# Earlier first-image load, reordered masked-spectrum evacuation on ScalarE and VectorE, and two layer-1 split chunks moved into the conv3 loop

A Trainium2 kernel in raw Bass, reviewed for correctness before it was run.

## The reference

~~~python
import numpy as np
import jax
import jax.numpy as jnp
def _softmax(x, axis=-1):
    return jax.nn.softmax(x, axis=axis)
def _gelu(x):
    return jax.nn.gelu(x, approximate=True)
def _silu(x):
    return jax.nn.silu(x)
def _sigmoid(x):
    return jax.nn.sigmoid(x)
def _layernorm(x, axis=-1, eps=1e-5):
    m = jnp.mean(x, axis=axis, keepdims=True)
    v = jnp.var(x, axis=axis, keepdims=True)
    return (x - m) / jnp.sqrt(v + eps)
def _scatter_add(tgt, idx, src, axis=0):
    return tgt.at[idx].add(src)
def _segment_sum(src, seg, n):
    return jax.ops.segment_sum(src, seg, n)
kernel_name = 'mk_conv_preact_d4_conv_nchw64_45350d'
def setup_inputs(seed: int = 0):
    np.random.seed(seed)
    _w = jnp.asarray
    def _rec_inputs():
        import jax
        import jax.numpy as jnp
        _gk = jax.random.key(seed)
        x = -8.268e-05 + 0.9999 * jax.random.normal(jax.random.fold_in(_gk, 1), (32, 64, 112, 112), jnp.float32)
        return x
    x = _rec_inputs()
    def _L0_conv_setup():
        import jax, jax.numpy as jnp
        import numpy as np
        import math
        B, C_IN, C_OUT, H, W = (64, 64, 64, 112, 112)
        A_MAX, T = (3, 8)
        def _spiral_offsets(c_in, a_max, t):
            offs = []
            for c in range(c_in):
                if a_max == 0:
                    dh, dw = (0, 0)
                else:
                    if 0 <= c < c_in / 2:
                        ac = math.floor(2 * a_max / c_in * c)
                    else:
                        ac = math.floor(2 * a_max - 2 * a_max / c_in * c)
                    angle = c * 2 * math.pi / t
                    dh = round(ac * math.cos(angle))
                    dw = round(ac * math.sin(angle))
                offs.append((dh, dw))
            return np.asarray(offs, dtype=np.int32)
        key = jax.random.key(seed)
        kx, kw = jax.random.split(key)
        x = jax.random.normal(kx, (B, C_IN, H, W), dtype=jnp.float32)
        weight = jax.random.normal(kw, (C_IN, C_OUT), dtype=jnp.float32)
        bias = jnp.zeros((C_OUT,), dtype=jnp.float32)
        offsets = jnp.asarray(_spiral_offsets(C_IN, A_MAX, T))
        return {'x': x, 'weight': weight, 'bias': bias, 'offsets': offsets}
    _L0_conv_all = _L0_conv_setup()
    _L0_conv_in = {k: v for k, v in _L0_conv_all.items() if k in ('weight', 'bias', 'offsets', )}
    del _L0_conv_all
    def _L1_conv_setup():
        import jax, jax.numpy as jnp
        import numpy as np
        from jax import lax
        STRIDE = 1
        PAD = 1
        key = jax.random.key(seed)
        k1, k2 = jax.random.split(key)
        X = jax.random.normal(k1, (16, 64, 256, 256), dtype=jnp.float32)
        K = jax.random.normal(k2, (3, 3), dtype=jnp.float32)
        return {'X': X, 'K': K}
    _L1_conv_all = _L1_conv_setup()
    _L1_conv_in = {k: v for k, v in _L1_conv_all.items() if k in ('K', )}
    del _L1_conv_all
    def _L2_conv_setup():
        import jax, jax.numpy as jnp
        import numpy as np
        from jax import lax
        EPS = 1e-05
        def _conv3x3(x, w, b):
            y = lax.conv_general_dilated(x, w, window_strides=(1, 1), padding='SAME', dimension_numbers=('NCHW', 'OIHW', 'NCHW'))
            return y + b[None, :, None, None]
        def _bn(x, g, be, m, v):
            inv = g / jnp.sqrt(v + EPS)
            return x * inv[None, :, None, None] + (be - m * inv)[None, :, None, None]
        def _haar_edge(x):
            B, C, H, W = x.shape
            xr = x.reshape(B, C, H // 2, 2, W // 2, 2)
            a = xr[:, :, :, 0, :, 0]
            b = xr[:, :, :, 0, :, 1]
            c = xr[:, :, :, 1, :, 0]
            d = xr[:, :, :, 1, :, 1]
            return (3.0 * a - b - c - d) * 0.5
        key = jax.random.key(seed)
        ks = jax.random.split(key, 4)
        B, C, H, W = (8, 64, 256, 256)
        x = jax.random.normal(ks[0], (B, C, H, W), dtype=jnp.float32)
        w1 = jax.random.normal(ks[1], (C, C, 3, 3), dtype=jnp.float32) * 0.05
        w2 = jax.random.normal(ks[2], (C, C, 3, 3), dtype=jnp.float32) * 0.05
        a_prelu = jnp.full((1,), 0.25, dtype=jnp.float32)
        zeros = jnp.zeros((C,), dtype=jnp.float32)
        ones = jnp.ones((C,), dtype=jnp.float32)
        return {'x': x, 'w1': w1, 'b1': zeros, 'g1': ones, 'be1': zeros, 'm1': zeros, 'v1': ones, 'a_prelu': a_prelu, 'w2': w2, 'b2': zeros, 'g2': ones, 'be2': zeros, 'm2': zeros, 'v2': ones}
    _L2_conv_all = _L2_conv_setup()
    _L2_conv_in = {k: v for k, v in _L2_conv_all.items() if k in ('w1', 'b1', 'g1', 'be1', 'm1', 'v1', 'a_prelu', 'w2', 'b2', 'g2', 'be2', 'm2', 'v2', )}
    del _L2_conv_all
    def _L3_conv_setup():
        import jax, jax.numpy as jnp
        import numpy as np
        MASK_RADIUS = 30.0
        def _fft_mask(height, width, mode):
            cht, cwt = (height // 2, width // 2)
            fy, fx = jnp.meshgrid(jnp.arange(height), jnp.arange(width // 2 + 1), indexing='ij')
            dist = jnp.sqrt((fx - cwt).astype(jnp.float32) ** 2 + (fy - cht).astype(jnp.float32) ** 2)
            if mode == 'high':
                return (dist > MASK_RADIUS).astype(jnp.float32)
            return (dist <= MASK_RADIUS).astype(jnp.float32)
        key = jax.random.key(seed)
        k1, k2, k3 = jax.random.split(key, 3)
        B, Cin, Cout, H, W, K = (4, 64, 64, 128, 128, 3)
        x = jax.random.normal(k1, (B, Cin, H, W), dtype=jnp.float32)
        weight = jax.random.normal(k2, (Cout, Cin, K, K), dtype=jnp.float32) * 0.1
        bias = jax.random.normal(k3, (Cout,), dtype=jnp.float32) * 0.1
        return {'x': x, 'weight': weight, 'bias': bias}
    _L3_conv_all = _L3_conv_setup()
    _L3_conv_in = {k: v for k, v in _L3_conv_all.items() if k in ('weight', 'bias', )}
    del _L3_conv_all
    return {
        "x": x,
        "L0_conv_weight": _L0_conv_in["weight"],
        "L0_conv_bias": _L0_conv_in["bias"],
        "L0_conv_offsets": _L0_conv_in["offsets"],
        "L1_conv_K": _L1_conv_in["K"],
        "L2_conv_w1": _L2_conv_in["w1"],
        "L2_conv_b1": _L2_conv_in["b1"],
        "L2_conv_g1": _L2_conv_in["g1"],
        "L2_conv_be1": _L2_conv_in["be1"],
        "L2_conv_m1": _L2_conv_in["m1"],
        "L2_conv_v1": _L2_conv_in["v1"],
        "L2_conv_a_prelu": _L2_conv_in["a_prelu"],
        "L2_conv_w2": _L2_conv_in["w2"],
        "L2_conv_b2": _L2_conv_in["b2"],
        "L2_conv_g2": _L2_conv_in["g2"],
        "L2_conv_be2": _L2_conv_in["be2"],
        "L2_conv_m2": _L2_conv_in["m2"],
        "L2_conv_v2": _L2_conv_in["v2"],
        "L3_conv_weight": _L3_conv_in["weight"],
        "L3_conv_bias": _L3_conv_in["bias"],
    }
def reference(x, L0_conv_weight, L0_conv_bias, L0_conv_offsets, L1_conv_K, L2_conv_w1, L2_conv_b1, L2_conv_g1, L2_conv_be1, L2_conv_m1, L2_conv_v1, L2_conv_a_prelu, L2_conv_w2, L2_conv_b2, L2_conv_g2, L2_conv_be2, L2_conv_m2, L2_conv_v2, L3_conv_weight, L3_conv_bias):
    import jax
    import jax.numpy as jnp
    def _L0_conv_ref(x, weight, bias, offsets):
        import jax, jax.numpy as jnp
        import numpy as np
        import math
        B, C_IN, C_OUT, H, W = (64, 64, 64, 112, 112)
        A_MAX, T = (3, 8)
        def _spiral_offsets(c_in, a_max, t):
            offs = []
            for c in range(c_in):
                if a_max == 0:
                    dh, dw = (0, 0)
                else:
                    if 0 <= c < c_in / 2:
                        ac = math.floor(2 * a_max / c_in * c)
                    else:
                        ac = math.floor(2 * a_max - 2 * a_max / c_in * c)
                    angle = c * 2 * math.pi / t
                    dh = round(ac * math.cos(angle))
                    dw = round(ac * math.sin(angle))
                offs.append((dh, dw))
            return np.asarray(offs, dtype=np.int32)
        P = A_MAX
        b, c, h, w = x.shape
        x_padded = jnp.pad(x, ((0, 0), (0, 0), (P, P), (P, P)))
        h_idx = (P + offsets[:, 0])[:, None] + jnp.arange(h)[None, :]
        w_idx = (P + offsets[:, 1])[:, None] + jnp.arange(w)[None, :]
        c_idx = jnp.arange(c)
        sampled = x_padded[:, c_idx[:, None, None], h_idx[:, :, None], w_idx[:, None, :]]
        out = jnp.einsum('bchw,co->bohw', sampled, weight) + bias[None, :, None, None]
        return out
    def _L1_conv_ref(X, K):
        import jax, jax.numpy as jnp
        import numpy as np
        from jax import lax
        STRIDE = 1
        PAD = 1
        B, C, H, W = X.shape
        x = X.reshape(B * C, 1, H, W)
        k = K[None, None, :, :]
        out = lax.conv_general_dilated(x, k, window_strides=(STRIDE, STRIDE), padding=[(PAD, PAD), (PAD, PAD)], dimension_numbers=('NCHW', 'OIHW', 'NCHW'))
        Ho, Wo = (out.shape[2], out.shape[3])
        return out.reshape(B, C, Ho, Wo)
    def _L2_conv_ref(x, w1, b1, g1, be1, m1, v1, a_prelu, w2, b2, g2, be2, m2, v2):
        import jax, jax.numpy as jnp
        import numpy as np
        from jax import lax
        EPS = 1e-05
        def _conv3x3(x, w, b):
            y = lax.conv_general_dilated(x, w, window_strides=(1, 1), padding='SAME', dimension_numbers=('NCHW', 'OIHW', 'NCHW'))
            return y + b[None, :, None, None]
        def _bn(x, g, be, m, v):
            inv = g / jnp.sqrt(v + EPS)
            return x * inv[None, :, None, None] + (be - m * inv)[None, :, None, None]
        def _haar_edge(x):
            B, C, H, W = x.shape
            xr = x.reshape(B, C, H // 2, 2, W // 2, 2)
            a = xr[:, :, :, 0, :, 0]
            b = xr[:, :, :, 0, :, 1]
            c = xr[:, :, :, 1, :, 0]
            d = xr[:, :, :, 1, :, 1]
            return (3.0 * a - b - c - d) * 0.5
        edge = _haar_edge(x)
        edge = jax.image.resize(edge, x.shape, method='bilinear')
        h = _bn(_conv3x3(x, w1, b1), g1, be1, m1, v1)
        h = jnp.where(h > 0, h, a_prelu[0] * h)
        h = _bn(_conv3x3(h, w2, b2), g2, be2, m2, v2)
        return x + h + edge
    def _L3_conv_ref(x, weight, bias):
        import jax, jax.numpy as jnp
        import numpy as np
        MASK_RADIUS = 30.0
        def _fft_mask(height, width, mode):
            cht, cwt = (height // 2, width // 2)
            fy, fx = jnp.meshgrid(jnp.arange(height), jnp.arange(width // 2 + 1), indexing='ij')
            dist = jnp.sqrt((fx - cwt).astype(jnp.float32) ** 2 + (fy - cht).astype(jnp.float32) ** 2)
            if mode == 'high':
                return (dist > MASK_RADIUS).astype(jnp.float32)
            return (dist <= MASK_RADIUS).astype(jnp.float32)
        B, Cin, H, W = x.shape
        x = x.astype(jnp.float32)
        fft_x = jnp.fft.rfft2(x)
        fft_x = jnp.fft.fftshift(fft_x, axes=(-2, -1))
        kernel_fft = jnp.fft.rfft2(weight, s=(H, W))
        mask = _fft_mask(H, W, 'high')
        fft_x = fft_x * mask
        fft_out = jnp.einsum('bihw,oihw->bohw', fft_x, kernel_fft)
        out = jnp.fft.irfft2(fft_out, s=(H, W))
        return out + bias[None, :, None, None]
    def _gn(v, G=32, eps=1e-5):
        B_, C_, H_, W_ = v.shape
        g = v.reshape(B_, G, C_ // G, H_, W_)
        m = jnp.mean(g, axis=(2, 3, 4), keepdims=True)
        s = jnp.var(g, axis=(2, 3, 4), keepdims=True)
        return ((g - m) / jnp.sqrt(s + eps)).reshape(v.shape)
    def _ln_c(v, eps=1e-6):
        m = jnp.mean(v, axis=1, keepdims=True)
        s = jnp.var(v, axis=1, keepdims=True)
        return (v - m) / jnp.sqrt(s + eps)
    def _ln_t(v, eps=1e-5):
        m = jnp.mean(v, axis=-1, keepdims=True)
        s = jnp.var(v, axis=-1, keepdims=True)
        return (v - m) / jnp.sqrt(s + eps)
    def _to_tokens(v):
        B_, C_, H_, W_ = v.shape
        return v.reshape(B_, C_, H_ * W_).transpose(0, 2, 1)
    def _from_tokens(t, like):
        B_, C_, H_, W_ = like.shape
        return t.transpose(0, 2, 1).reshape(B_, C_, H_, W_)
    x = x + _L0_conv_ref(_gn(x), L0_conv_weight, L0_conv_bias, L0_conv_offsets)
    x = x + _L1_conv_ref(_gn(x), L1_conv_K)
    x = x + _L2_conv_ref(_gn(x), L2_conv_w1, L2_conv_b1, L2_conv_g1, L2_conv_be1, L2_conv_m1, L2_conv_v1, L2_conv_a_prelu, L2_conv_w2, L2_conv_b2, L2_conv_g2, L2_conv_be2, L2_conv_m2, L2_conv_v2)
    x = x + _L3_conv_ref(_gn(x), L3_conv_weight, L3_conv_bias)
    return x
_drawn_inputs = setup_inputs
def setup_inputs(seed=0):
    import zlib
    import numpy as np
    out = dict(_drawn_inputs(seed))
    spreads = {'L0_conv_bias': (0.0, 0.8),
     'L2_conv_b1': (0.0, 0.8),
     'L2_conv_g1': (1.0, 0.6),
     'L2_conv_be1': (0.0, 0.8),
     'L2_conv_m1': (0.0, 0.692),
     'L2_conv_v1': (1.0, 0.6),
     'L2_conv_b2': (0.0, 0.8),
     'L2_conv_g2': (1.0, 0.6),
     'L2_conv_be2': (0.0, 0.8),
     'L2_conv_m2': (0.0, 0.683),
     'L2_conv_v2': (1.0, 0.6)}
    factors = {'L3_conv_bias': 5.824}
    for name, (base, spread) in spreads.items():
        noise = np.random.default_rng([zlib.crc32(name.encode()), seed]).standard_normal(out[name].shape)
        drawn = base * np.exp(spread * noise) if base else spread * noise
        out[name] = jnp.asarray(drawn.astype(out[name].dtype))
    for name, factor in factors.items():
        out[name] = (out[name] * factor).astype(out[name].dtype)
    return out
~~~

## The kernel before

This version passed the check below.

Parts that the change does not touch are left out, as marked.

~~~python
from contextlib import ExitStack
import numpy as np
import concourse.bass as bass
from concourse import mybir
from concourse.alu_op_type import AluOpType as ALU
F32, F16, I32 = mybir.dt.float32, mybir.dt.float16, mybir.dt.int32
ACT = mybir.ActivationFunctionType
N, C, H, W = 32, 64, 112, 112
HALF = H // 2
HALF1 = HALF + 1
R = 4
NB = R * W
K0 = HALF // R
K1 = K0 + 1
PADS = 4
PITCH = W + PADS
ROW = 2 * PITCH
REACH = 3
SHIFTED = H + 2 * REACH
GUARD = 8
YROW = 2 * (W + 2)
YROWS = H + 4
UNITS = 7
U = 2 * R
EARLY = 4
PLANES = 4
STEPS = C // PLANES + 3
FFTS = C // PLANES
MASKED = 61
EPS = 1e-5
WSCALE = 256.0
KSCALE = 16.0
W2SCALE = 64.0
FFT_AT = 3
L0_AT = 4
X_AT = 2
GN1_AT = 8
L0_WITH = 4
SETUP_V = 21
MSCALE = 8.0
# ... lines 41 to 49 left out
def build(nc, x, offsets, w0, k1, delta, w1, w2, w3, params, average, edge, edge_ends, spectrum,
          mask, out):
    ctx = ExitStack()
    with ctx:
        def sb(name, shape, dt):
            return ctx.enter_context(nc.sbuf_tensor(name, shape, dt))
        def sem(name):
            return ctx.enter_context(nc.semaphore(name))
        shifted = nc.dram_tensor("shifted", (GUARD + C * SHIFTED * ROW + GUARD,), F16, kind="Internal").ap()
        rows3 = nc.dram_tensor("rows3", (C, H + 2, ROW), F16, kind="Internal").ap()
        rowsy = nc.dram_tensor("rowsy", (C, YROWS, YROW), F16, kind="Internal").ap()
        X = sb("X", [128, HALF, W], F32)
        FRONT = PADS
        A = sb("A", [128, FRONT + (HALF + 2) * ROW], F16)
# ... lines 64 to 72 left out
        Y = sb("Y", [128, 2, U + 2, YROW], F16)
# ... lines 74 to 80 left out
        MK = sb("MK", [128, 6 * 128], F32)
        M1 = sb("M1", [128, 6 * 128], F32)
        M3 = sb("M3", [128, 6 * 128], F32)
        FK = sb("FK", [128, 6 * 128], F32)
# ... lines 85 to 90 left out
        ED = sb("ED", [128, 6, 128], F16)
        EE = sb("EE", [128, 8, 128], F16)
        SP = sb("SP", [H, 4, 2, W], F16)
        MA = sb("MA", [H, MASKED], F32)
        AV = sb("AV", [128, 128], F32)
        PR = sb("PR", [128, 16], F32)
        GN = sb("GN", [128, 4, 16], F32)
        ST = [sb(f"ST{q}", [128, K1 + 1, 6], F32) for q in range(4)]
        OFFI = sb("OFFI", [1, 2 * C], I32)
        OFF = sb("OFF", [1, C], I32)
        OFFB = sb("OFFB", [1, 2 * C], I32)
        PS = [ctx.enter_context(nc.psum_tensor(f"PS{k}", [128, 512], F32)) for k in range(8)]
        CB = 3
        PSS, PF = PS[3], PS[4:8]
        BIAS0, G1, BE1, MM1, V1, B1, G2, BE2, MM2, V2, B2, BIAS3, ALPHA = range(13)
        PC = sb("PC", [128, 16], F32)
# ... lines 107 to 109 left out
        ASIZE = FRONT + (HALF + 2) * ROW
# ... lines 111 to 131 left out
        BN = [14, 14, 16, 16]
# ... lines 133 to 136 left out
        RS = [2, 2, 7, 2]
        hi = [sem(f"hi{q}") for q in range(4)]
        lo = [sem(f"lo{q}") for q in range(4)]
        TC = [K0, K0, K1, K1]
# ... lines 141 to 155 left out
        c3_mm, c3_ev, c3_add = sem("c3_mm"), sem("c3_ev"), sem("c3_add")
        f_mm = [sem(f"f_mm{s}") for s in range(4)]
        f_hi = [sem(f"f_hi{s}") for s in range(4)]
        f_lo = [sem(f"f_lo{s}") for s in range(4)]
        f_mask = sem("f_mask")
        y_wrap = sem("y_wrap")
        SLOT_UNITS = [4, 3]
        EDGES = 8
        def edges_with(k):
            return {K0 - 2: (UNITS - 2,), K0 - 1: (UNITS - 1, UNITS)}.get(k, (k // 2 - 1,) if k % 2 == 1 and k >= 3 else ())
        def due(i, per, n):
            return i * per + n
        def gather(eng, offset_reg, channels):
            for c in channels:
                eng.reg_load(offset_reg, OFF[0:1, c:c + 1])
                first = eng.snap(offset_reg, min_val=GUARD - REACH, max_val=GUARD + 2 * REACH * ROW + REACH)
                plane = shifted[bass.ds(first + c * SHIFTED * ROW, H * ROW)].rearrange("(j q e) -> q j e", q=2, e=ROW)
                eng.dma_start(bass.AP(A, c * ASIZE + FRONT + ROW, [[C * ASIZE, 2], [ROW, HALF], [1, ROW]]), plane)\
                   .then_inc(gathered[c // 16], 16)
        def program(iteration, tail):
            def run(eng):
                iteration(eng, 0, 0, back=False, front=True)
                with eng.Fori(1, N - 2, 2) as i:
                    iteration(eng, i, 1, back=True, front=True)
                    iteration(eng, i + 1, 0, back=True, front=True)
                iteration(eng, N - 1, 1, back=True, front=False)
                tail(eng, N - 1, 1)
            return run
        zero_planes = at(Hb, ASIZE, [[1, REACH * ROW]], 0, pn=C)
        block = ctx.enter_context(nc.Block())
        @block.sync
        def _(eng):
            consts = [(M0[:, :], w0), (MK[:, :], k1), (M1[:, :], w1), (M3[:, :], w3), (FK[:, :], w2),
                      (D1[:, :], delta), (PR[:, 0:13], params), (AV[:, :], average), (ED[:, :, :], edge),
                      (EE[:, :, :], edge_ends), (SP[:, :, :, :], spectrum), (MA[:, :], mask)]
            eng.dma_start(OFFI[:, :], offsets).then_inc(offs_in, 16)
            for dst, src in consts:
                eng.dma_start(dst, src).then_inc(const_in, 16)
            eng.wait_ge(zeroed, 4)
            for r0 in (0, REACH + H):
                eng.dma_start(bass.AP(shifted.tensor, GUARD + r0 * ROW, [[SHIFTED * ROW, C], [1, REACH * ROW]]),
                              zero_planes).then_inc(guards_out, 16)
            for off in (0, GUARD + C * SHIFTED * ROW):
                eng.dma_start(bass.AP(shifted.tensor, off, [[GUARD, 1], [1, GUARD]]),
                              at(Hb, ASIZE, [[1, GUARD]], 0, pn=1)).then_inc(guards_out, 16)
            offset_reg = eng.alloc_register("spatial_offset_even")
            def load_x(n, u):
                j0 = U * u
                for par in range(2):
                    src = x[n, :, :, :] if isinstance(n, int) else x[bass.ds(n, 1), :, :, :].rearrange("o c h w -> (o c) h w")
                    src = src.rearrange("c (j q) w -> q c j w", q=2)[par][:, j0:j0 + U, :]
                    eng.dma_start(X[par * C:(par + 1) * C, j0:j0 + U, :], src).then_inc(x_in[u], 16)
            def store_t0(n, u):
                eng.wait_ge(lo[0], due(n, TC[0], 2 * u + 2))
                for par in range(2):
                    dst = bass.AP(shifted.tensor, GUARD + (REACH + 2 * U * u + par) * ROW,
                                  [[SHIFTED * ROW, C], [2 * ROW, U], [1, ROW]])
                    eng.dma_start(dst, stage[par * C:(par + 1) * C, u % 2, 0:U, :]).then_inc(st0_out[u % 2], 16)
            def load_planes(b, j):
                if 2 * j - 2 > 0:
                    eng.wait_ge(f_mm[0], due(b, FFTS, 2 * j - 2))
                eng.dma_start(planes[:, j % 2, :, :],
                              rows3[8 * j:8 * j + 8, 1:H + 1, :].rearrange("c h e -> h c e"))\
                   .then_inc(planes_in[j % 2], 16)
            def store_y(b, g):
                eng.wait_ge(y_wrap, due(b, FFTS, g + 1))
                src = ystage[:, g % 2, :, :, :].rearrange("h c p e -> h c (p e)")
                dst = rowsy[PLANES * g:PLANES * (g + 1), :, :].rearrange("c h e -> h c e")
                eng.dma_start(dst[3:H + 3], src).then_inc(y_out[g % 2], 16)
                eng.dma_start(dst[0:3], src[H - 3:H]).then_inc(y_out[g % 2], 16)
                eng.dma_start(dst[H + 3:H + 4], src[0:1]).then_inc(y_out[g % 2], 16)
            def store_t3(i, u):
                eng.wait_ge(lo[3], due(i, TC[3], min(2 * u + 2, K1) if u < UNITS - 1 else K1))
                s0, n = unit(u)
                for par in range(2):
                    dst = bass.AP(rows3.tensor, (2 * s0 + (1 - par)) * ROW, [[(H + 2) * ROW, C], [2 * ROW, n], [1, ROW]])
                    eng.dma_start(dst, stage[par * C:(par + 1) * C, u % 2, 0:n, :]).then_inc(st3_out[u % 2], 16)
            def store_out(b, buf, u):
                eng.wait_ge(c3_add, due(b, K1, 2 * u + 2 if u < UNITS - 1 else K1))
                s0, n = unit(u)
                dst = out[b, :, :, :] if isinstance(b, int) else out[bass.ds(b, 1), :, :, :].rearrange("o c h w -> (o c) h w")
                e1 = min(s0 + n, HALF)
                stored = out_early if u < EARLY else out_late
                eng.dma_start(dst.rearrange("c (j q) w -> q c j w", q=2)[0][:, s0:e1, :],
                              X2[buf][0:C, s0:e1, :]).then_inc(stored, 16)
# ... lines 241 to 249 left out
            def spectrum_step(b, s):
                if s >= 3:
                    store_y(b, s - 3)
                if s % 2 == 1 and 2 <= s // 2 + 2 < 8:
                    load_planes(b, s // 2 + 2)
            def iteration(eng, i, buf, back, front):
                n, b = i + 1, i - 1
                for s in range(STEPS):
                    if back:
                        spectrum_step(b, s)
                    if front and X_AT <= s < X_AT + UNITS:
                        if s == X_AT:
                            eng.wait_ge(lo[1], due(i, TC[1], TC[1]))
                        load_x(n, s - X_AT)
                if front:
                    for p in range(4):
                        eng.wait_ge(gathered[p], due(i, 256, 256))
                    for u in range(UNITS):
                        store_t0(n, u)
                    front_done(n)
# ... lines 270 to 273 left out
                for k in range(K1):
                    if k == 3 and back:
                        eng.wait_ge(f_mm[0], due(b, FFTS, FFTS))
                    for c in split3_with(k):
                        if c == K1 - 1 or c % 2 == 1 and c < K1 - 2:
                            store_t3(i, min(c // 2, UNITS - 1))
                    if back and k % 2 == 1 and k >= 5 and (k - 5) // 2 < EARLY:
                        store_out(b, 1 - buf, (k - 5) // 2)
                t3_stored(i)
                load_planes(i, 0)
                load_planes(i, 1)
                if back:
                    for u in range(EARLY, UNITS):
                        store_out(b, 1 - buf, u)
            def tail(eng, b, buf):
                for s in range(STEPS):
                    spectrum_step(b, s)
                for u in range(UNITS):
                    store_out(b, buf, u)
                eng.wait_ge(out_early, 32 * EARLY * N)
                eng.wait_ge(out_late, 1 + 32 * (UNITS - EARLY) * N)
            eng.sem_inc(out_late, 1)
            for u in range(UNITS):
                load_x(0, u)
            eng.wait_ge(guards_out, 64)
            for u in range(UNITS):
                store_t0(0, u)
            front_done(0)
            eng.wait_ge(setup_v, SETUP_V)
            eng.sem_inc(a_free, 1)
            gather(eng, offset_reg, range(0, C, 2))
            program(iteration, tail)(eng)
        @block.tensor
        def _(eng):
            def products(dst, terms, opens=True):
                for t, (lhs, rhs) in enumerate(terms):
                    mm = nc.tensor.matmul(dst, lhs, rhs, start=opens and t == 0, stop=t == len(terms) - 1)
                return mm
            def three(lhs_hi, lhs_lo, rhs_hi, rhs_lo):
                return [(lhs_hi, rhs_hi), (lhs_hi, rhs_lo), (lhs_lo, rhs_hi)]
            def conv_terms(w, rhs):
                terms = []
# ... lines 316 to 329 left out
            def average(q, i, step):
                eng.wait_ge(gv[q], due(i, 6, 1 if step == 0 else 5))
                col = 2 * q + step
                src = GN[:, q, 0:1] if step == 0 else GN[:, q, 5:6]
                nc.tensor.matmul(PSS[:, col:col + 1], AV[:, :], src, start=True, stop=True).then_inc(gp[q], 1)
            def layer1(i, k):
                s0, n = chunk(k)
# ... lines 337 to 394 left out
            def spectrum_step(b, s):
                g = s
                if g < FFTS:
# ... lines 398 to 401 left out
                    for c in range(PLANES):
                        pl = planes[:, (g // 2) % 2, (g % 2) * PLANES + c, :]
                        mm = products(PF[0][0:W, c * W:(c + 1) * W],
                                      [(pl[:, 0:W], SP[:, 0, 0, :]), (pl[:, 0:W], SP[:, 0, 1, :]),
                                       (pl[:, PITCH:PITCH + W], SP[:, 0, 0, :])])
                    mm.then_inc(f_mm[0], 1)
                g = s - 1
                if 0 <= g < FFTS:
# ... lines 410 to 412 left out
                    products(PF[1][0:H, 0:NB], three(SP[:, 1, 0, :], SP[:, 1, 1, :], z1[:, g % 2, 0, :], z1[:, g % 2, 1, :]))\
                        .then_inc(f_mm[1], 1)
                g = s - 2
                if 0 <= g < FFTS:
# ... lines 417 to 419 left out
                    for c in range(PLANES):
                        mm = products(PF[2][0:H, c * W:(c + 1) * W],
                                      [(z2[:, g % 2, 0, c, :], SP[:, 2, 0, :]), (z2[:, g % 2, 0, c, :], SP[:, 2, 1, :]),
                                       (z2[:, g % 2, 1, c, :], SP[:, 2, 0, :])])
                    mm.then_inc(f_mm[2], 1)
                g = s - 3
                if 0 <= g < FFTS:
# ... lines 427 to 429 left out
                    products(PF[3][0:H, 0:NB], three(SP[:, 3, 0, :], SP[:, 3, 1, :], z3[:, g % 2, 0, :], z3[:, g % 2, 1, :]))\
                        .then_inc(f_mm[3], 1)
            def iteration(eng, i, buf, back, front):
                n, b = i + 1, i - 1
# ... lines 434 to 448 left out
                for k in range(K0):
# ... lines 450 to 452 left out
                    if back and k == 3:
                        for s in range(4):
                            eng.wait_ge(f_lo[s], due(b, FFTS * (2 if s == 1 else 1), FFTS * (2 if s == 1 else 1)))
                    for e in edges_with(k):
                        edges(i, e)
# ... lines 458 to 498 left out
        def _(eng):
            offset_reg = eng.alloc_register("spatial_offset_odd")
            def act(dst, src, **kw):
                return nc.scalar.activation(dst, src, ACT.Identity, **kw)
            def split_hi(q, i, k, src, dst):
                if k == 0:
                    eng.wait_ge(gv[q], due(i, 6, 2))
                act(dst, src, bias=GN[:, q, 2:3]).then_inc(hi[q], 1)
            def staged(k, n, part):
                u = min(k // 2, UNITS - 1)
                return stage[:, u % 2, R * k - U * u:R * k - U * u + n, part * PITCH:part * PITCH + W]
            def split0(n, k, first=False):
                u = k // 2
                if k % 2 == 0:
                    eng.wait_ge(x_in[u], due(n, 32, 32))
                if k % 2 == 0:
                    if u < 2:
# ... lines 516 to 519 left out
                split_hi(0, n, k, slots(X, R * k, R), staged(k, R, 0))
            def split1(i, k):
                split_hi(1, i, k, slots(X, R * k, R), win(A, R * k, R, 0))
            def split2(i, buf, k):
                s0, n = chunk(k)
                split_hi(2, i, k, slots(X2[buf], s0, n), win(A, s0, n, 0))
            def split3(i, buf, k, front):
                s0, n = chunk(k)
                u = min(k // 2, UNITS - 1)
                if k % 2 == 0 and k // 2 < UNITS:
                    if u < 2:
                        eng.wait_ge(st0_out[u % 2], due(i + 1 if front else i, 32 * SLOT_UNITS[u % 2], 32 * SLOT_UNITS[u % 2]))
                    else:
                        eng.wait_ge(st3_out[u % 2], due(i, 32 * SLOT_UNITS[u % 2], 32 * (u // 2)))
                split_hi(3, i, k, slots(X2[buf], s0, n), staged(k, n, 0))
            def fold(q, i, dst, src):
                eng.wait_ge(gr[q], due(i, RS[q], 2))
                act(dst, src, scale=GN[:, q, 8:9]).then_inc(fh[q], 1)
            def fold1(i):
                eng.wait_ge(fk, due(i, 3, 3))
                act(PKw[:, 0, :], FK[:, :]).then_inc(fh[1], 1)
            def layer1(i, buf, k):
                s0, n = chunk(k)
                eng.wait_ge(l1_mm, due(i, K1, k + 1))
                act(slots(X2[buf], s0, n), bank(PS[k % CB], n * W), bias=GN[:, 1, 3:4], scale=1.0 / KSCALE).then_inc(l1_ev, 1)
            def conv1(i, k):
                eng.wait_ge(c1_mm, due(i, K0, k + 1))
# ... lines 547 to 549 left out
                nc.scalar.activation(relu[:, k % 2, :], act2, ACT.Relu, bias=PC[:, BB1:BB1 + 1], scale=PC[:, S1:S1 + 1]).then_inc(c1_act, 1)
                act(leak[:, k % 2, :], act2, bias=PC[:, AB1:AB1 + 1], scale=PC[:, AS1:AS1 + 1]).then_inc(c1_act, 1)
            def conv1_hi(i, k):
                eng.wait_ge(c1_h, due(i, K0, k + 1))
                act(win(Hb, R * k, R, 0), relu[:, k % 2, :].rearrange("p (s w) -> p s w", w=W)).then_inc(c1_hi, 1)
            def edges(i, buf, e, first):
                s0, n, stride = (U * e + 1, min(U, HALF - U * e - 1), 1) if e < UNITS else (0, 2, HALF)
                if e == 0:
                    eng.wait_ge(gr[2], due(i, RS[2], RS[2]))
                eng.wait_ge(lo[2], due(i, TC[2], min(2 * e + 3, K1)))
                rows = slots(X2[buf], s0, n, stride)
                act(rows, rows, bias=GN[:, 2, 11:12], scale=GN[:, 2, 9:10]).then_inc(ed_act, 1)
                eng.wait_ge(ed_mm, due(i, EDGES, e + 1))
                if e > 0 or not first:
                    eng.wait_ge(ed_add, due(i, 3 * EDGES, max(0, 3 * e - 1)))
                p = PF[e % 4]
                act(g3[:, 0:n, :], bank(p, n * HALF, HALF), scale=GN[:, 2, 12:13]).then_inc(ed_act, 1)
                act(g1[:, 0:n, 1:HALF + 1], bank(p, n * HALF, HALF), scale=GN[:, 2, 13:14]).then_inc(ed_act, 1)
                for dst, src in ((0, 0), (HALF + 1, HALF - 1)):
                    act(g1[:, 0:n, dst:dst + 1], bass.AP(p, src, [[512, 128], [HALF, n], [1, 1]]), scale=GN[:, 2, 13:14])\
                        .then_inc(ed_act, 1)
            def conv3(b, k):
                s0, n = chunk(k)
                eng.wait_ge(c3_mm, due(b, K1, k + 1))
                if k - 1 > 0:
                    eng.wait_ge(c3_add, due(b, K1, k - 1))
                act(last_tmp[:, k % 2, 0:n * W], PS[k % CB][:, 0:n * W], bias=PR[:, BIAS3:BIAS3 + 1], scale=1.0 / WSCALE)\
                    .then_inc(c3_ev, 1)
            def spectrum_step(b, s):
                inv = 1.0 / MSCALE
                g = s
                if g < FFTS:
                    eng.wait_ge(f_mm[0], due(b, FFTS, g + 1))
                    if g - 1 > 0:
                        eng.wait_ge(f_mm[1], due(b, FFTS, g - 1))
                    act(z1[:, g % 2, 0, :], PF[0][0:W, 0:NB], scale=inv).then_inc(f_hi[0], 1)
                g = s - 1
                if 0 <= g < FFTS:
                    eng.wait_ge(f_mask, due(b, FFTS, g + 1))
                    if g - 1 > 0:
                        eng.wait_ge(f_mm[2], due(b, FFTS, g - 1))
                    act(z2[:, g % 2, 0, :, 0:MASKED], zm[:, g % 2, :, :]).then_inc(f_hi[1], 1)
                    act(z2[:, g % 2, 0, :, MASKED:W],
                        bass.AP(PF[1], MASKED, [[512, H], [W, PLANES], [1, W - MASKED]]), scale=inv).then_inc(f_hi[1], 1)
                g = s - 2
                if 0 <= g < FFTS:
                    eng.wait_ge(f_mm[2], due(b, FFTS, g + 1))
                    if g - 1 > 0:
                        eng.wait_ge(f_mm[3], due(b, FFTS, g - 1))
                    act(z3[:, g % 2, 0, :], PF[2][0:H, 0:NB], scale=inv).then_inc(f_hi[2], 1)
                g = s - 3
                if 0 <= g < FFTS:
                    eng.wait_ge(f_mm[3], due(b, FFTS, g + 1))
                    if 48 * (g // 2) > 0:
                        eng.wait_ge(y_out[g % 2], due(b, 16 * 3 * FFTS // 2, 48 * (g // 2)))
                    act(ystage[:, g % 2, :, 0, 2:W + 2], bank(PF[3], NB, W, H), scale=inv).then_inc(f_hi[3], 1)
            def load_y(b, u):
                if u == 0:
                    for p in range(2):
                        eng.wait_ge(y_out[p], due(b, 16 * 3 * FFTS // 2, 16 * 3 * FFTS // 2))
                if 2 * u - 2 > 0:
                    eng.wait_ge(c3_mm, due(b, K1, 2 * u - 2))
                s0, n = unit(u)
                for par in range(2):
                    src = bass.AP(rowsy.tensor, (2 * s0 + (1 - par)) * YROW, [[YROWS * YROW, C], [2 * YROW, n + 1], [1, YROW]])
                    eng.dma_start(Y[par * C:(par + 1) * C, u % 2, 0:n + 1, :], src).then_inc(y_in[u % 2], 16)
            def iteration(eng, i, buf, back, front):
                n, b = i + 1, i - 1
                for k in range(K1):
                    for c in range(6 + 2 * k, min(8 + 2 * k, K0)):
                        split1(i, c)
                    if back and k == U // R * EARLY:
                        eng.wait_ge(out_late, due(i - 2, 32 * (UNITS - EARLY), 32 * (UNITS - EARLY) + 1))
                    layer1(i, buf, k)
                    if back and k >= FFT_AT:
                        spectrum_step(b, k - FFT_AT)
                if back:
# ... lines 627 to 639 left out
                for k in range(K0):
# ... lines 641 to 643 left out
                    if k >= 1:
                        conv1_hi(i, k - 1)
                    if back and k < 3:
                        spectrum_step(b, STEPS - 3 + k)
                    if front and 3 <= k < 10:
                        split0(n, 2 * (k - 3), not back)
                        split0(n, 2 * (k - 3) + 1, not back)
# ... lines 651 to 653 left out
                if front:
                    fold(0, n, P0w[:, 0, :], M0[:, :])
                if back:
                    fold(3, b, P3w[:, 0, :], M3[:, :])
                if front:
                    eng.wait_ge(a_free, due(n, 1, 1))
                if back:
                    load_y(b, 0)
                    load_y(b, 1)
                if front:
                    gather(eng, offset_reg, range(1, C, 2))
                for k in range(K1):
                    if back:
                        conv3(b, k)
                        if k % 2 == 1 and k // 2 + 2 < UNITS:
                            load_y(b, k // 2 + 2)
                    if front and k == GN1_AT + 3:
                        fold1(n)
                    for c in split3_with(k):
                        split3(i, buf, c, front)
                if front:
                    for c in range(6):
                        split1(n, c)
                if back:
                    eng.wait_ge(out_early, due(b, 32 * EARLY, 32 * EARLY))
            def tail(eng, b, buf):
                for s in range(STEPS):
                    spectrum_step(b, s)
                fold(3, b, P3w[:, 0, :], M3[:, :])
                load_y(b, 0)
                load_y(b, 1)
                for k in range(K1):
                    conv3(b, k)
                    if k % 2 == 1 and k // 2 + 2 < UNITS:
                        load_y(b, k // 2 + 2)
            eng.wait_ge(const_in, 16 * 12)
            act(P2w[:, 0, :], FK[:, :], scale=W2SCALE).then_inc(setup_a, 1)
            eng.wait_ge(zeroed, 4)
            eng.wait_ge(setup_v, SETUP_V)
            for k in range(K0):
# ... lines 694 to 697 left out
            for k in range(6):
                split1(0, k)
            fold1(0)
            program(iteration, tail)(eng)
        @block.vector
        def _(eng):
            v = nc.vector
            def stats(q, i, col, src):
                v.bn_stats(ST[q][:, col, :], src).then_inc(bn[q], 1)
            def flat(t, size, s0, n, p0=0, pn=128):
                return at(t, size, [[1, n * W]], s0 * W, p0, pn)
            def stats0(q, i, k):
                stats(q, i, k, flat(X, HALF * W, R * k, R))
            def stats1(q, i, buf, j):
                size = HALF1 * W
                if j < K0:
                    s0 = R * j + 1
                    stats(q, i, j, flat(X2[buf], size, s0, min(R, HALF - s0)))
                else:
                    v.bn_stats(ST[q][0:C, K0, :], flat(X2[buf], size, 0, 1, 0, C)).then_inc(bn[q], 1)
                    v.bn_stats(ST[q][C:2 * C, K0, :], flat(X2[buf], size, HALF, 1, C, C)).then_inc(bn[q], 1)
# ... lines 719 to 733 left out
            def variance(q, i):
                eng.wait_ge(gp[q], due(i, 2, 2))
                v.tensor_scalar(GN[:, q, 6:7], PSS[:, 2 * q + 1:2 * q + 2], EPS, None, ALU.add).then_inc(gv[q], 1)
            def split_lo(q, i, k, src, dst, hi_part):
                eng.wait_ge(hi[q], due(i, TC[q], k + 1))
                v.scalar_tensor_tensor(dst, src, GN[:, q, 2:3], hi_part, op0=ALU.add, op1=ALU.subtract).then_inc(lo[q], 1)
            def staged(k, n, part):
                u = min(k // 2, UNITS - 1)
                return stage[:, u % 2, R * k - U * u:R * k - U * u + n, part * PITCH:part * PITCH + W]
            def split0(n, k):
                split_lo(0, n, k, slots(X, R * k, R), staged(k, R, 1), staged(k, R, 0))
            def split1(i, k):
                split_lo(1, i, k, slots(X, R * k, R), win(A, R * k, R, 1), win(A, R * k, R, 0))
            def split2(i, buf, k):
# ... lines 748 to 755 left out
            def split3(i, buf, k):
                s0, n = chunk(k)
                split_lo(3, i, k, slots(X2[buf], s0, n), staged(k, n, 1), staged(k, n, 0))
            def fold(q, i, dst, src, hi_part):
                eng.wait_ge(fh[q], due(i, 1, 1))
                v.scalar_tensor_tensor(dst, src, GN[:, q, 8:9], hi_part, op0=ALU.mult, op1=ALU.subtract).then_inc(fl[q], 1)
            def fold1(i):
                eng.wait_ge(gr[1], due(i, RS[1], 2))
# ... lines 764 to 784 left out
                if k == 0:
                    eng.wait_ge(ed_add, due(i, 3 * EDGES, 3 * EDGES))
                eng.wait_ge(c2_mm, due(i, K1, k + 1))
                rows = slots(X2[buf], s0, n)
                v.scalar_tensor_tensor(rows, bank(PS[k % CB], n * W), PC[:, S2:S2 + 1], rows, op0=ALU.mult, op1=ALU.add)\
                    .then_inc(c2_ev, 1)
            def spectrum_step(b, s):
                inv = 1.0 / MSCALE
                g = s
                if g < FFTS:
                    eng.wait_ge(f_hi[0], due(b, FFTS, g + 1))
                    v.scalar_tensor_tensor(z1[:, g % 2, 1, :], PF[0][0:W, 0:NB], inv, z1[:, g % 2, 0, :],
                                           op0=ALU.mult, op1=ALU.subtract).then_inc(f_lo[0], 1)
                g = s - 1
                if 0 <= g < FFTS:
                    eng.wait_ge(f_mm[1], due(b, FFTS, g + 1))
                    v.tensor_tensor(zm[:, g % 2, :, :], bass.AP(PF[1], 0, [[512, H], [W, PLANES], [1, MASKED]]),
                                    bass.AP(MA, 0, [[MASKED, H], [0, PLANES], [1, MASKED]]), ALU.mult).then_inc(f_mask, 1)
                    eng.wait_ge(f_hi[1], due(b, 2 * FFTS, 2 * g + 2))
                    v.scalar_tensor_tensor(z2[:, g % 2, 1, :, MASKED:W],
                                           bass.AP(PF[1], MASKED, [[512, H], [W, PLANES], [1, W - MASKED]]), inv,
                                           z2[:, g % 2, 0, :, MASKED:W], op0=ALU.mult, op1=ALU.subtract).then_inc(f_lo[1], 1)
                    v.tensor_tensor(z2[:, g % 2, 1, :, 0:MASKED], zm[:, g % 2, :, :], z2[:, g % 2, 0, :, 0:MASKED],
                                    ALU.subtract).then_inc(f_lo[1], 1)
                g = s - 2
                if 0 <= g < FFTS:
                    eng.wait_ge(f_hi[2], due(b, FFTS, g + 1))
                    v.scalar_tensor_tensor(z3[:, g % 2, 1, :], PF[2][0:H, 0:NB], inv, z3[:, g % 2, 0, :],
                                           op0=ALU.mult, op1=ALU.subtract).then_inc(f_lo[2], 1)
                g = s - 3
                if 0 <= g < FFTS:
                    eng.wait_ge(f_hi[3], due(b, FFTS, g + 1))
                    v.scalar_tensor_tensor(ystage[:, g % 2, :, 1, 2:W + 2], bank(PF[3], NB, W, H), inv,
                                           ystage[:, g % 2, :, 0, 2:W + 2], op0=ALU.mult, op1=ALU.subtract).then_inc(f_lo[3], 1)
            def layer0_stats(i, chunks):
                for k in chunks:
                    layer0(i, k)
                    if k >= 1:
                        eng.wait_ge(l0_ev, due(i, K0, k))
                        stats0(1, i, k - 1)
                    if k == K0 - 1:
# ... lines 826 to 828 left out
            def iteration(eng, i, buf, back, front):
                n, b = i + 1, i - 1
                for k in range(K1):
                    for c in range(6 + 2 * k, min(8 + 2 * k, K0)):
                        split1(i, c)
                    if front and k >= 8:
                        for c in range(2 * (k - 8), min(2 * (k - 8) + 2, K0)):
                            if c % 2 == 0:
                                eng.wait_ge(x_in[c // 2], due(n, 32, 32))
                            stats0(0, n, c)
                    if k >= 2:
                        eng.wait_ge(l1_ev, due(i, K1, k))
                        stats1(2, i, buf, k - 2)
                    if back and k >= FFT_AT:
                        spectrum_step(b, k - FFT_AT)
                eng.wait_ge(l1_ev, due(i, K1, K1))
# ... lines 845 to 864 left out
                for k in range(K0):
# ... lines 866 to 868 left out
                    if k >= 1:
                        conv1_lo(i, k - 1)
                    if back and k < 3:
                        spectrum_step(b, STEPS - 3 + k)
                    if front and k == 2:
                        center(0, n)
                    if front and k == 4:
                        variance(0, n)
                    if front and 3 <= k < 10:
                        split0(n, 2 * (k - 3))
                        split0(n, 2 * (k - 3) + 1)
# ... lines 880 to 889 left out
                        stats1(3, i, buf, k - 2)
                eng.wait_ge(c2_ev, due(i, K1, K1))
                stats1(3, i, buf, K0 - 1)
                stats1(3, i, buf, K0)
                aggregate(3, i)
                for k in range(K1):
                    if k == 2:
                        center(3, i)
                    if front:
                        layer0_stats(n, layer0_with(k))
                        if k == GN1_AT + 1:
                            center(1, n)
                        if k == GN1_AT + 2:
                            variance(1, n)
                        if k == GN1_AT + 3:
                            fold1(n)
                        if k == GN1_AT + 4:
                            fold1_lo(n)
                    for c in split3_with(k):
                        split3(i, buf, c)
                    if k == 2:
                        variance(3, i)
                if front:
                    for c in range(6):
                        split1(n, c)
            def tail(eng, b, buf):
                for s in range(STEPS):
                    spectrum_step(b, s)
                fold(3, b, P3w[:, 1, :], M3[:, :], P3w[:, 0, :])
            eng.wait_ge(offs_in, 16)
            eng.wait_ge(const_in, 16 * 12)
            def pc(c):
                return PC[:, c:c + 1]
            def pr(c):
                return PR[:, c:c + 1]
            for c, value in ((HALFM, -0.5), (ONE, 1.0), (KS, KSCALE), (WS, WSCALE)):
                v.memset(pc(c), value).then_inc(setup_v, 1)
            v.tensor_scalar(pc(VE1), pr(V1), EPS, None, ALU.add).then_inc(setup_v, 1)
            v.tensor_scalar(pc(VE2), pr(V2), EPS, None, ALU.add).then_inc(setup_v, 1)
            v.tensor_scalar(OFFB[:, :], OFFI[:, :], float(-REACH), float(REACH), ALU.max, ALU.min).then_inc(setup_v, 1)
            eng.wait_ge(setup_v, 7)
            v.scalar_tensor_tensor(OFFI[:, 0:C], OFFB[:, 0:2 * C:2], float(ROW), OFFB[:, 1:2 * C:2],
# ... lines 932 to 952 left out
            for k in range(K0):
                if k % 2 == 0:
                    eng.wait_ge(x_in[k // 2], 32)
                stats0(0, 0, k)
            aggregate(0, 0)
# ... lines 958 to 1098 left out
def kernel(x, L0_conv_weight, L0_conv_bias, L0_conv_offsets, L1_conv_K, L2_conv_w1, L2_conv_b1, L2_conv_g1,
# ... lines 1100 to 1141 left out
    aps = {n: nc.dram_tensor(n, a.shape, mybir.dt.from_np(a.dtype), kind="ExternalInput").ap() for n, a in arrays.items()}
    aps["out"] = nc.dram_tensor("out", (N, C, H, W), F32, kind="ExternalOutput").ap()
# ... lines 1144 to 1147 left out
~~~

## The change

The change shortens three serial stretches. The first image's loads are queued ahead of the constants, so the first group statistics can start sooner. In the spectrum pipeline, ScalarE evacuates the unmasked columns of `PF[1]` as soon as the matmul is done instead of waiting for VectorE's masked product, and VectorE consumes the two halves as they arrive. The first two layer-1 split chunks of the next image move into the conv3 loop, so the tensor engine finds its layer-1 input sooner.

~~~diff
--- before.py
+++ after.py
@@ -184,11 +184,19 @@
         zero_planes = at(Hb, ASIZE, [[1, REACH * ROW]], 0, pn=C)
         block = ctx.enter_context(nc.Block())
         @block.sync
         def _(eng):
+            def load_x(n, u):
+                j0 = U * u
+                for par in range(2):
+                    src = x[n, :, :, :] if isinstance(n, int) else x[bass.ds(n, 1), :, :, :].rearrange("o c h w -> (o c) h w")
+                    src = src.rearrange("c (j q) w -> q c j w", q=2)[par][:, j0:j0 + U, :]
+                    eng.dma_start(X[par * C:(par + 1) * C, j0:j0 + U, :], src).then_inc(x_in[u], 16)
             consts = [(M0[:, :], w0), (MK[:, :], k1), (M1[:, :], w1), (M3[:, :], w3), (FK[:, :], w2),
                       (D1[:, :], delta), (PR[:, 0:13], params), (AV[:, :], average), (ED[:, :, :], edge),
                       (EE[:, :, :], edge_ends), (SP[:, :, :, :], spectrum), (MA[:, :], mask)]
+            for u in range(UNITS):
+                load_x(0, u)
             eng.dma_start(OFFI[:, :], offsets).then_inc(offs_in, 16)
             for dst, src in consts:
                 eng.dma_start(dst, src).then_inc(const_in, 16)
             eng.wait_ge(zeroed, 4)
@@ -198,14 +206,8 @@
             for off in (0, GUARD + C * SHIFTED * ROW):
                 eng.dma_start(bass.AP(shifted.tensor, off, [[GUARD, 1], [1, GUARD]]),
                               at(Hb, ASIZE, [[1, GUARD]], 0, pn=1)).then_inc(guards_out, 16)
             offset_reg = eng.alloc_register("spatial_offset_even")
-            def load_x(n, u):
-                j0 = U * u
-                for par in range(2):
-                    src = x[n, :, :, :] if isinstance(n, int) else x[bass.ds(n, 1), :, :, :].rearrange("o c h w -> (o c) h w")
-                    src = src.rearrange("c (j q) w -> q c j w", q=2)[par][:, j0:j0 + U, :]
-                    eng.dma_start(X[par * C:(par + 1) * C, j0:j0 + U, :], src).then_inc(x_in[u], 16)
             def store_t0(n, u):
                 eng.wait_ge(lo[0], due(n, TC[0], 2 * u + 2))
                 for par in range(2):
                     dst = bass.AP(shifted.tensor, GUARD + (REACH + 2 * U * u + par) * ROW,
@@ -292,10 +294,8 @@
                     store_out(b, buf, u)
                 eng.wait_ge(out_early, 32 * EARLY * N)
                 eng.wait_ge(out_late, 1 + 32 * (UNITS - EARLY) * N)
             eng.sem_inc(out_late, 1)
-            for u in range(UNITS):
-                load_x(0, u)
             eng.wait_ge(guards_out, 64)
             for u in range(UNITS):
                 store_t0(0, u)
             front_done(0)
@@ -584,14 +584,15 @@
                         eng.wait_ge(f_mm[1], due(b, FFTS, g - 1))
                     act(z1[:, g % 2, 0, :], PF[0][0:W, 0:NB], scale=inv).then_inc(f_hi[0], 1)
                 g = s - 1
                 if 0 <= g < FFTS:
-                    eng.wait_ge(f_mask, due(b, FFTS, g + 1))
+                    eng.wait_ge(f_mm[1], due(b, FFTS, g + 1))
                     if g - 1 > 0:
                         eng.wait_ge(f_mm[2], due(b, FFTS, g - 1))
-                    act(z2[:, g % 2, 0, :, 0:MASKED], zm[:, g % 2, :, :]).then_inc(f_hi[1], 1)
                     act(z2[:, g % 2, 0, :, MASKED:W],
                         bass.AP(PF[1], MASKED, [[512, H], [W, PLANES], [1, W - MASKED]]), scale=inv).then_inc(f_hi[1], 1)
+                    eng.wait_ge(f_mask, due(b, FFTS, g + 1))
+                    act(z2[:, g % 2, 0, :, 0:MASKED], zm[:, g % 2, :, :]).then_inc(f_hi[1], 1)
                 g = s - 2
                 if 0 <= g < FFTS:
                     eng.wait_ge(f_mm[2], due(b, FFTS, g + 1))
                     if g - 1 > 0:
@@ -668,12 +669,15 @@
                         if k % 2 == 1 and k // 2 + 2 < UNITS:
                             load_y(b, k // 2 + 2)
                     if front and k == GN1_AT + 3:
                         fold1(n)
+                    if front and k == K1 - 2:
+                        split1(n, 0)
+                        split1(n, 1)
                     for c in split3_with(k):
                         split3(i, buf, c, front)
                 if front:
-                    for c in range(6):
+                    for c in range(2, 6):
                         split1(n, c)
                 if back:
                     eng.wait_ge(out_early, due(b, 32 * EARLY, 32 * EARLY))
             def tail(eng, b, buf):
@@ -799,12 +803,13 @@
                 if 0 <= g < FFTS:
                     eng.wait_ge(f_mm[1], due(b, FFTS, g + 1))
                     v.tensor_tensor(zm[:, g % 2, :, :], bass.AP(PF[1], 0, [[512, H], [W, PLANES], [1, MASKED]]),
                                     bass.AP(MA, 0, [[MASKED, H], [0, PLANES], [1, MASKED]]), ALU.mult).then_inc(f_mask, 1)
-                    eng.wait_ge(f_hi[1], due(b, 2 * FFTS, 2 * g + 2))
+                    eng.wait_ge(f_hi[1], due(b, 2 * FFTS, 2 * g + 1))
                     v.scalar_tensor_tensor(z2[:, g % 2, 1, :, MASKED:W],
                                            bass.AP(PF[1], MASKED, [[512, H], [W, PLANES], [1, W - MASKED]]), inv,
                                            z2[:, g % 2, 0, :, MASKED:W], op0=ALU.mult, op1=ALU.subtract).then_inc(f_lo[1], 1)
+                    eng.wait_ge(f_hi[1], due(b, 2 * FFTS, 2 * g + 2))
                     v.tensor_tensor(z2[:, g % 2, 1, :, 0:MASKED], zm[:, g % 2, :, :], z2[:, g % 2, 0, :, 0:MASKED],
                                     ALU.subtract).then_inc(f_lo[1], 1)
                 g = s - 2
                 if 0 <= g < FFTS:
@@ -904,14 +909,17 @@
                         if k == GN1_AT + 3:
                             fold1(n)
                         if k == GN1_AT + 4:
                             fold1_lo(n)
+                    if front and k == K1 - 2:
+                        split1(n, 0)
+                        split1(n, 1)
                     for c in split3_with(k):
                         split3(i, buf, c)
                     if k == 2:
                         variance(3, i)
                 if front:
-                    for c in range(6):
+                    for c in range(2, 6):
                         split1(n, c)
             def tail(eng, b, buf):
                 for s in range(STEPS):
                     spectrum_step(b, s)
~~~

## The check

The check is the build for the chip, then a run in the instruction-level simulator with its race detector on. The run must end, and the outputs must be finite and agree with the reference within bounds. The ways it can end:

A. it passes
B. a data race: two accesses to the same memory (SBUF, PSUM or DRAM) that nothing orders, a PSUM bank conflict among them
C. a semaphore race: a wait that different increments can meet, or an increment or clear that is not ordered with a wait and can change what the wait sees
D. deadlock or hang: instructions wait on each other for ever, whether the build finds the cycle, the simulator stops, or the run times out
E. NaN or inf turns up in an output or on the way
F. wrong values: finite, but they differ from the reference by more than the check allows
G. a read of memory that was never written or still holds another tile's data, or an access out of bounds
H. the build refuses the kernel: no space, an operand or instruction that the hardware rules do not allow, or a check of the builder such as low-precision accumulation
I. the chip stops the program with an error

## The review, before the run

**Spectrum step, bank `PF[1]` (highest risk).**
- Before, ScalarE began with `eng.wait_ge(f_mask, due(b, FFTS, g + 1))`. VectorE's masked read of `PF[1]` was therefore complete before ScalarE read the bank. VectorE's second read waited for `f_hi[1]` at 2g+2, so all three reads formed a chain.
- VectorE waits for the same `f_mm[1]` value and reads `bass.AP(PF[1], 0, ...)` into `zm`.
- Nothing orders these two reads. ScalarE's `f_mask` wait now stands after its read, and VectorE's `f_hi[1]` wait stands after its `zm` product.
- The columns are disjoint in each plane (0..60 and 61..111). However, 4·112 = 448 fp32 columns fit one 2 KiB bank, and both reads span the same 112 partitions.
- The Trainium skill's PSUM page says two engines on one bank and quadrant at once collide even when both read and even at disjoint columns. Both engines are released by the same matmul, so overlap is possible for 16 groups in each image.
- The remaining doubt is whether the race detector counts two reads of one bank. A rule on overlapping bytes with at least one write would stay silent.

**Rest of that step.**
- `f_hi[1]` still gets two increments per group, both from ScalarE in order. VectorE's waits at 2g+1 and 2g+2 match the new order: unmasked part first, then masked part.
- `zm` read-after-write holds: the final subtract waits for 2g+2, which follows ScalarE's `f_mask` wait. Reuse of `zm[:, g % 2]` holds because VectorE passed 2(g−1)+2 one group earlier.
- `z2` reuse is still guarded by `f_mm[2]` at g−1. Across images, ScalarE has already waited for `f_mm[2]` at 16 in the last z3 step.
- PE's wait before rewriting `PF[1]` is not shown. Both `f_lo[1]` increments still follow ScalarE's `PF[1]` read, so a wait on either one keeps the bank safe.

**Early `split1(n, 0)` and `split1(n, 1)`.**
- K1 is 15, so they run at k = 13 on both engines, before that trip's `split3`. The later loops start at 2, so `hi[1]` and `lo[1]` still total 14 per image in order.
- `split_hi` at chunk 0 waits for `gv[1]` at 6n+2. VectorE's `center(1, n)` at k = 9 comes after all layer-0 statistics. X is therefore final, and the layer-0 matmuls have finished with `A`.
- Conv3 takes its rows from `Y`, so `A` is not in use there.
- Deadlock: VectorE at k = 13 waits for ScalarE at k = 13. ScalarE needs `c3_mm` at 14, `c3_add` at 12 and `gv[1]` before these two chunks. In the code shown, none of these depends on VectorE's k = 13 work. Both engines keep the same split order, so no cycle appears.
- With `front` false, neither early nor late chunks run.

**Early `load_x(0, u)`.**
- The helper is defined before use. Each `x_in[u]` still gets 2·16 = 32, which matches VectorE's wait of 32.
- X needs no zero fill, and the `zeroed` wait still precedes the guard stores that read `Hb`. No visible setup instruction uses X as scratch.
- `const_in` still reaches 192, and `offs_in` is unchanged.

**Shapes and numerics.** All operands, dtypes and formulas are unchanged. If the run completes undisturbed, the values are the same.

**Least trust.** ScalarE's `act(z2[:, g % 2, 0, :, MASKED:W], ...)` against VectorE's `v.tensor_tensor(zm[:, g % 2, :, :], ...)`, both on `PF[1]`.

Chances: A 31%, B 59%, C 2%, D 3%, E 0.5%, F 1.5%, G 1%, H 1%, I 1%.

Forecast: B

## The result

The version failed with a data race.

~~~text
PsumBankConflict: PSUM bank conflict (core 0): DVE READ(PS5) and the earlier Activation READ(PS5) both use PSUM bank 5, partitions 0-31, and nothing orders them: the earlier instruction is Activation instruction #261 and engine DVE is only synchronized with Activation instructions through #260. Two engines may not access one 2048-byte PSUM bank within the same 32-partition quadrant at the same time, reads included and whether or not their bytes overlap (here partitions 0-111 on Activation and 0-111 on DVE): the bank is one single-ported RAM per partition and the hardware does not arbitrate. On trn2 the NEFF runs to completion and NRT reports TRAINIUM_NC_ERROR_TYPE_PSUM_COLLISION (NRT_EXEC_COMPLETED_WITH_ERR, code 1004), a colliding read can return corrupted data and a colliding Activation or DVE write is mostly dropped; measured for every pairing of a PE write, an Activation read or write and a DVE read or write in one block, clean across quadrants and across banks. Order the two with a semaphore wait, or put them on different banks. (neuron-cc's scheduler fences such pairs, in a pass concourse does not run; Tile serializes the accesses to each PSUM bank.)
Prior Instruction I-11360 : ACT Activation wait:S[f_mm1]>=R[Activation_tmp_11347] out=[dt.float16@z2_set+61:[[1792, 112], [112, 4], [1, 51]]] in=[dt.float32@PS5_set+61:[[512, 112], [112, 4], [1, 51]], 0, 0.125, 0] func=ActivationFunctionType.Identity  update:S[f_hi1]++1
Current Instruction I-14834 : DVE TensorTensor wait:S[f_mm1]>=R[DVE_tmp_14821] out=[dt.float32@zm_set:[[488, 112], [1, 244]]] in=[dt.float32@PS5_set:[[512, 112], [112, 4], [1, 61]], dt.float32@MA_set:[[61, 112], [0, 4], [1, 61]]] op=AluOpType.mult  update:S[f_mask]++1
~~~

## The repair

A later version passed the same check. Against the failing version:

~~~diff
--- before.py
+++ after.py
@@ -579,24 +579,23 @@
                 inv = 1.0 / MSCALE
                 g = s
                 if g < FFTS:
                     eng.wait_ge(f_mm[0], due(b, FFTS, g + 1))
                     if g - 1 > 0:
                         eng.wait_ge(f_mm[1], due(b, FFTS, g - 1))
                     act(z1[:, g % 2, 0, :], PF[0][0:W, 0:NB], scale=inv).then_inc(f_hi[0], 1)
                 g = s - 1
                 if 0 <= g < FFTS:
-                    eng.wait_ge(f_mm[1], due(b, FFTS, g + 1))
+                    eng.wait_ge(f_mask, due(b, FFTS, g + 1))
                     if g - 1 > 0:
                         eng.wait_ge(f_mm[2], due(b, FFTS, g - 1))
                     act(z2[:, g % 2, 0, :, MASKED:W],
                         bass.AP(PF[1], MASKED, [[512, H], [W, PLANES], [1, W - MASKED]]), scale=inv).then_inc(f_hi[1], 1)
-                    eng.wait_ge(f_mask, due(b, FFTS, g + 1))
                     act(z2[:, g % 2, 0, :, 0:MASKED], zm[:, g % 2, :, :]).then_inc(f_hi[1], 1)
                 g = s - 2
                 if 0 <= g < FFTS:
                     eng.wait_ge(f_mm[2], due(b, FFTS, g + 1))
                     if g - 1 > 0:
                         eng.wait_ge(f_mm[3], due(b, FFTS, g - 1))
                     act(z3[:, g % 2, 0, :], PF[2][0:H, 0:NB], scale=inv).then_inc(f_hi[2], 1)
                 g = s - 3
                 if 0 <= g < FFTS:
~~~

## Which parts matter

Each of these was run through the same check:

- only the part of the repair at lines 588 to 588 (from `eng.wait_ge(f_mm[1], due(b, FFTS, g + 1))`) of the failing version: passed the check
- only the part of the repair at lines 593 to 593 (from `eng.wait_ge(f_mask, due(b, FFTS, g + 1))`) of the failing version: read memory that it had not written, or went out of bounds ("RuntimeError: Attempt to read data for sbuf tensor zm (id: 15) accessed memory that's uninitialized")

## Why

**The fault.** `PF` is `PS[4:8]`, so `PF[1]` is `PS5`, the bank in the message. In stage g of the spectrum pipeline three instructions read it after the matmul:

- ScalarE's `act(z2[:, g % 2, 0, :, MASKED:W], ...)`, columns 61..111 of each plane.
- VectorE's `v.tensor_tensor(zm[:, g % 2, :, :], ...)`, columns 0..60 of each plane.
- VectorE's `v.scalar_tensor_tensor(z2[:, g % 2, 1, :, MASKED:W], ...)`, columns 61..111 again.

Before the change these formed a chain. VectorE's product incremented `f_mask`. ScalarE waited for `f_mask` at g + 1 before its read. VectorE's second read waited for `f_hi[1]`.

The change put `eng.wait_ge(f_mm[1], due(b, FFTS, g + 1))` in front of ScalarE's read and moved the `f_mask` wait behind it. VectorE's product waits for the same `f_mm[1]` value. One matmul therefore releases both engines, and in that stage neither waits for the other's first read of the bank before making its own. The printed pair shows this: both instructions carry a wait on `f_mm1`, and their inputs are `PS5_set+61` and `PS5_set`.

The message says DVE is synchronized with Activation through #260, while the read is #261. The code fits that. In a step with g = s below FFTS, VectorE waits for `f_hi[0]`, which ScalarE's `z1` copy increments. ScalarE's next activation is the `PF[1]` read. So VectorE's knowledge of ScalarE ends one instruction short.

Disjoint columns do not help. The four planes take 448 fp32 columns of one 2048-byte bank, and both reads cover partitions 0-111. The checker judges by bank and quadrant, reads included.

**The repair.** Line 588 goes back to `eng.wait_ge(f_mask, due(b, FFTS, g + 1))`. The run with that line alone passed, so it is the whole cure. It is a real ordering: VectorE's product completes, then ScalarE reads, then VectorE's second read follows through `f_hi[1]` at 2g + 1. With the unmasked copy now first, that value means exactly that ScalarE's `PF[1]` read is done.

Deleting the `f_mask` wait at line 593 cures nothing. Once line 588 waits for the same value, the second wait is redundant: the run that kept it passed, and so did the full repair, which drops it. Deleted alone, it left ScalarE's copy of `zm` with no wait on VectorE's product, and the run stopped with "Attempt to read data for sbuf tensor zm (id: 15) accessed memory that's uninitialized". So in the failing version that wait ordered the `zm` data but stood too late to order the bank.

The repair gives up ScalarE's early start on `PF[1]`. It keeps the unmasked-first order and VectorE's split waits at 2g + 1 and 2g + 2. The early `load_x`, the moved `split1` chunks and VectorE's split waits stayed in the version that passed, so they are not the cause.

**Not settled.** The register-held waits place the reported pair in the loop body, and the offsets fit an even g. The exact image and group are not shown. Whether the run with only line 593 removed would also have met the bank conflict is not shown, since it stopped first on `zm`. Moving VectorE's product behind its wait for `f_hi[1]` at 2g + 1 should also order the two; not run.

## On a chip

Yes, if the two reads overlap in time, which the common release by `f_mm[1]` allows: the run can end with status 1004 and either read could return wrong data, which would then flow through `z2` or `zm` into the output. This rests on the tool message and on the Trainium skill's page "PSUM — Partial Sum Buffer", which reports ScalarE-read against VectorE-read collisions measured on trn2, disjoint columns included. This kernel was not run on a chip.

## The review in hindsight

The review forecast B and named the exact pair that the tool reported. The step that decided it was comparing the waits on both engines before and after the change. ScalarE's `f_mask` wait "now stands after its read, and VectorE's `f_hi[1]` wait stands after its `zm` product", so nothing ordered the two first reads.

It then closed the usual excuses with numbers. 4·112 = 448 fp32 columns lie in one bank, the partitions are the same 112, and read against read still collides.

Its 31% for a pass rested on one stated doubt, that a detector working on overlapping bytes with a write would stay silent. The result settles that: the check covers reads and ignores byte overlap. The review also closed the moved `split1` chunks, the early loads and the new `f_hi[1]` counts as safe. The repaired version kept all of these and passed.

## What to carry to other kernels

When a wait moves later or is swapped for an earlier producer's semaphore, list everything the old wait ordered, not only the data it names. Here `f_mask` guarded both the `zm` data and the turn of two engines on one PSUM bank. For every PSUM bank, check that ScalarE's and VectorE's accesses are ordered even when both are reads of disjoint columns. Two consumers that wait for the same matmul count are not ordered with each other by that wait.
